# A change to a kernel

A Trainium2 kernel in raw Bass for eight cores. Each change is traced through the code before it is run; then its result is given, and at the end why.

## The inputs

From the reference program:

~~~python
kernel_name = 'mk_sandwich_d1_jaxref_1024_3c224f'
def setup_inputs(seed: int = 0):
    np.random.seed(seed)
    _w = jnp.asarray
    def _L0_attn_setup():
        import jax, jax.numpy as jnp
        import numpy as np
        D_MODEL = 1024
        NUM_HEADS = 16
        D_K = D_MODEL // NUM_HEADS
        key = jax.random.key(seed)
        ks = jax.random.split(key, 9)
        s = 1.0 / np.sqrt(D_MODEL)
        x = jax.random.normal(ks[0], (2, 2048, D_MODEL), dtype=jnp.float32)
        Wq = jax.random.uniform(ks[1], (D_MODEL, D_MODEL), jnp.float32, -s, s)
        bq = jax.random.uniform(ks[2], (D_MODEL,), jnp.float32, -s, s)
        Wk = jax.random.uniform(ks[3], (D_MODEL, D_MODEL), jnp.float32, -s, s)
        bk = jax.random.uniform(ks[4], (D_MODEL,), jnp.float32, -s, s)
        Wv = jax.random.uniform(ks[5], (D_MODEL, D_MODEL), jnp.float32, -s, s)
        bv = jax.random.uniform(ks[6], (D_MODEL,), jnp.float32, -s, s)
        Wo = jax.random.uniform(ks[7], (D_MODEL, D_MODEL), jnp.float32, -s, s)
        bo = jax.random.uniform(ks[8], (D_MODEL,), jnp.float32, -s, s)
        return {'x': x, 'Wq': Wq, 'bq': bq, 'Wk': Wk, 'bk': bk, 'Wv': Wv, 'bv': bv, 'Wo': Wo, 'bo': bo}
    _L0_attn_in = _L0_attn_setup()
    def _L0_ffn_setup():
        import jax, jax.numpy as jnp
        import numpy as np
        DIM = 1024
        HIDDEN = 3072
        SCALE = 1.0 / 127.0
        def _dequant(w_int, dtype):
            return w_int.astype(dtype) * jnp.asarray(SCALE, dtype)
        key = jax.random.key(seed)
        k_x, k_g, k_u, k_d = jax.random.split(key, 4)
        x = jax.random.normal(k_x, (4, 2048, DIM), dtype=jnp.float32)
        w_gate = jax.random.randint(k_g, (HIDDEN, DIM), -127, 128, dtype=jnp.int32)
        w_up = jax.random.randint(k_u, (HIDDEN, DIM), -127, 128, dtype=jnp.int32)
        w_down = jax.random.randint(k_d, (DIM, HIDDEN), -127, 128, dtype=jnp.int32)
        return {'x': x, 'w_gate': w_gate, 'w_up': w_up, 'w_down': w_down}
    _L0_ffn_in = _L0_ffn_setup()
    _d = {
        "L0_attn_x": _L0_attn_in["x"],
        "L0_attn_Wq": _L0_attn_in["Wq"],
        "L0_attn_bq": _L0_attn_in["bq"],
        "L0_attn_Wk": _L0_attn_in["Wk"],
        "L0_attn_bk": _L0_attn_in["bk"],
        "L0_attn_Wv": _L0_attn_in["Wv"],
        "L0_attn_bv": _L0_attn_in["bv"],
        "L0_attn_Wo": _L0_attn_in["Wo"],
        "L0_attn_bo": _L0_attn_in["bo"],
        "L0_ffn_w_gate": _L0_ffn_in["w_gate"],
        "L0_ffn_w_up": _L0_ffn_in["w_up"],
        "L0_ffn_w_down": _L0_ffn_in["w_down"],
    }
    _x0 = _d["L0_attn_x"]
    _d["L0_attn_x"] = jax.random.normal(jax.random.fold_in(jax.random.key(seed), 1), (32, 2048, 1024), dtype=_x0.dtype)
    del _x0
    return _d
~~~

## The kernel

This version passes the check below. Parts that the changes do not touch are left out, as marked.

~~~python
import contextlib
import numpy as np
import concourse.bass as bass
import concourse.mybir as mybir
from concourse.bass_utils import run_bass_kernel_spmd
F32 = mybir.dt.float32
BF16 = mybir.dt.bfloat16
I32 = mybir.dt.int32
AF = mybir.ActivationFunctionType
ALU = mybir.AluOpType
D = 1024
S = 2048
NSEQ = 4
FF = 3072
EPS = 1e-5
QSC = 1.0 / 127.0
NPAIR = 8
NHC = FF // 128
RING = 5
class Sem:
    def __init__(self, name):
        self.name = name
        self.count = 0
        self.handle = None
class Queues:
    def __init__(self):
        self.steps = {k: [] for k in ("sync", "tensor", "vector", "scalar", "gpsimd")}
        self.sems = []
        self.eng = {k: self.sem("q_" + k) for k in ("tensor", "vector", "scalar", "gpsimd")}
    def sem(self, name):
        s = Sem(name)
        self.sems.append(s)
        return s
    def put(self, engine, fn, after, sem=None, amt=1):
        toks = [t for t in after if t is not None]
        self.steps[engine].append((fn, toks, sem, amt))
        if sem is None:
            return None
        sem.count += amt
        return (sem, sem.count)
    def pe(self, fn, after=(), sig=False):
        return self.put("tensor", fn, after, self.eng["tensor"] if sig else None)
    def dve(self, fn, after=()):
        return self.put("vector", fn, after, self.eng["vector"])
    def act(self, fn, after=()):
        return self.put("scalar", fn, after, self.eng["scalar"])
    def pool(self, fn, after=()):
        return self.put("gpsimd", fn, after, self.eng["gpsimd"])
    def dma(self, fn, sem, after=(), engine="sync"):
        return self.put(engine, fn, after, sem, 16)
    def emit(self, nc, es):
        for s in self.sems:
            s.handle = es.enter_context(nc.semaphore(s.name))
        block = es.enter_context(nc.Block())
        def body_of(steps):
            def body(eng):
                held = {}
                for fn, toks, sem, amt in steps:
# ... lines 59 to 63 left out
                    if sem is not None:
                        inst.then_inc(sem.handle, amt)
            return body
        for name, opener in (("sync", block.sync), ("tensor", block.tensor),
# ... lines 68 to 70 left out
class Chunk:
    def __init__(self, go, units=()):
        self.go = go
        self.units = list(units)
def build_program(nseq=NSEQ):
    nblk = 4 * nseq
    nc = bass.Bass("TRN2", target_bir_lowering=False)
    dram = lambda n, shp, d, kind="Internal": nc.dram_tensor(n, shp, d, kind=kind).ap()
    X = dram("x", [nseq * S, D], F32, "ExternalInput")
    OUT = dram("out", [nseq * S, D], F32, "ExternalOutput")
    WSRC = {k: dram("w" + k, [4, 128, 2048], F32, "ExternalInput") for k in "kqvo"}
    WGU = dram("wgu", [NHC, 128, 2048], I32, "ExternalInput")
    WDN = dram("wdn", [128, NHC * D], I32, "ExternalInput")
    BKT = dram("bkt", [128, 8], F32, "ExternalInput")
    BQT = dram("bqt", [128, 8], F32, "ExternalInput")
    BV = dram("bv", [1, D], F32, "ExternalInput")
    BO = dram("bo", [1, D], F32, "ExternalInput")
    WBF = {k: dram("w" + k + "_bf", [4, 128, 2048], BF16) for k in "kqvo"}
    WGUB = dram("wgu_bf", [NHC, 128, 2048], BF16)
    KD = dram("k_d", [nseq * NPAIR, 128, S], BF16)
    VD = dram("v_d", [nseq * NPAIR, 128, 16 * 192], BF16)
    QD = dram("q_d", [nblk * NPAIR, 128, 512], BF16)
    X1D = dram("x1_d", [nseq * S, D], F32)
    es = contextlib.ExitStack()
    sb = lambda n, shp, d: es.enter_context(nc.sbuf_tensor(n, shp, d)).ap()
    wd_t = sb("wd_t", [128, NHC * D], BF16)
    ring = sb("ring", [128, RING * 2048], BF16)
# ... lines 98 to 102 left out
    KVW = 2048 + 512 + 16 * 192
    kv_t = sb("kv_t", [128, 2 * KVW], BF16)
    xin = sb("xin", [128, 2 * D], F32)
    lnb = sb("lnb", [128, 3 * D], BF16)
    xr = sb("xr", [128, 2 * D], F32)
# ... lines 108 to 123 left out
    NST = 6
# ... lines 125 to 128 left out
    ps = es.enter_context(nc.psum_tensor("ps", [128, 4096], F32)).ap()
# ... lines 130 to 139 left out
    q.dve(lambda e: e.memset(vst, 1.0))
    s_b = [q.sem("s_b%d" % i) for i in range(4)]
    t_bk = q.dma(lambda e: e.dma_start(out=bkt, in_=BKT), s_b[0])
    t_bq = q.dma(lambda e: e.dma_start(out=bqt, in_=BQT), s_b[1])
    cast_tok = {}
    def cast(key, dst, src):
        sem = q.sem("c_%s%d" % key)
        cast_tok[key] = q.dma(lambda e: e.dma_start(out=dst, in_=src), sem, engine="gpsimd")
    def cast_w(k, u):
        cast((k, u), WBF[k][u], WSRC[k][u])
    def cast_gu(u):
        cast(("g", u), WGUB[u], WGU[u])
    def cast_wd(u):
        c0, c1 = u * 2048, (u + 1) * 2048
        cast(("d", u), wd_t[:, c0:c1], WDN[:, c0:c1])
    def load_vo_bias():
        a = q.dma(lambda e: e.dma_start(out=bvb, in_=BV.broadcast_to([128, D])), s_b[2],
                  engine="gpsimd")
        b = q.dma(lambda e: e.dma_start(out=bob, in_=BO.broadcast_to([128, D])), s_b[3],
                  engine="gpsimd")
        return a, b
    s_ring = [q.sem("s_ring%d" % i) for i in range(RING)]
    unit_order = []
    unit_uses = {}
    unit_slot = {}
    unit_tok = {}
    slot_free = [None] * RING
    ring_state = {"loaded": 0, "released": 0}
    def load_units():
        while (ring_state["loaded"] < len(unit_order)
               and ring_state["loaded"] - ring_state["released"] < RING):
            k = ring_state["loaded"]
            key = unit_order[k]
            slot = k % RING
            kind, _, u = key
            src = WGUB[u] if kind == "g" else WBF[kind][u]
            unit_slot[key] = slot
            unit_tok[key] = q.dma(
                lambda e, slot=slot, src=src: e.dma_start(
                    out=ring[:, slot * 2048:(slot + 1) * 2048], in_=src),
                s_ring[slot], [slot_free[slot], cast_tok[(kind, u)]])
            ring_state["loaded"] += 1
    def unit_ap(key):
        s0 = unit_slot[key] * 2048
        return ring[:, s0:s0 + 2048]
    def unit_done(key, tok):
        unit_uses[key] -= 1
        if unit_uses[key] == 0:
            slot_free[unit_slot[key]] = tok
            ring_state["released"] += 1
            load_units()
    bank_free = [[] for _ in range(8)]
    fill = {"banks": [6, 7], "i": 0}
    def next_bank():
        b = fill["banks"][fill["i"] % len(fill["banks"])]
        fill["i"] += 1
        return b
    bg = []
    def pump(n):
        for _ in range(n):
            if not bg:
                return
            task = bg.pop(0)
            if next(task["gen"], None) is None:
                task["done"] = True
            else:
                bg.insert(min(1, len(bg)), task)
    def start_task(gen):
        task = {"gen": gen, "done": False}
        bg.append(task)
        return task
    def ensure(task):
        stuck = 0
        while not task["done"]:
            made = next(task["gen"], None)
            if made is None:
                task["done"] = True
                bg.remove(task)
            stuck = 0 if made else stuck + 1
            assert stuck < 4, "a task waits for a tile that is still held"
    st_i = {"n": 0}
    st_free = [None] * NST
    def stats(src, after):
        k = st_i["n"] % NST
        st_i["n"] += 1
        b0 = bst[:, 12 * k:12 * k + 6]
        b1 = bst[:, 12 * k + 6:12 * k + 12]
        ball = bst[:, 12 * k:12 * k + 12].rearrange("p (g x) -> p g x", x=6)
        m2 = mv[:, 2 * k:2 * k + 2]
        q.dve(lambda e: e.bn_stats(b0, src[:, 0:512]), list(after) + [st_free[k]])
        t = q.dve(lambda e: e.bn_stats(b1, src[:, 512:1024]))
        t = q.dve(lambda e: e.bn_aggr(m2, ball), [t])
        return k, t
    def rstd(k, t, scale):
        v = mv[:, 2 * k + 1:2 * k + 2]
        ve = rs[:, 2 * k:2 * k + 1]
        r = rs[:, 2 * k + 1:2 * k + 2]
        t = q.pool(lambda e: e.tensor_scalar(ve, v, scale, EPS, ALU.mult, ALU.add), [t, t_nh])
        return q.pool(lambda e: e.tensor_tensor(r, ve, nhalf, ALU.pow), [t])
# ... lines 239 to 242 left out
    lnb_sets = {1: [0, 1, 2], 3: [1, 2]}
    def lnb_slot(which):
        free = [sl for sl in lnb_sets[which] if not lnb_held[sl]]
        return free[0] if free else None
    def apply_ln(k, t, src, sl):
        lnb_held[sl] = True
        dst = lnb[:, sl * D:(sl + 1) * D]
        t = q.dve(lambda e: e.tensor_scalar(dst, src, mean_of(k), rstd_of(k),
                                            ALU.subtract, ALU.mult), [t, lnb_free[sl]])
        return t
    s_xin = [q.sem("s_xin%d" % i) for i in range(2)]
    xin_free = [None, None]
    ln1_res = {}
    def ln1_task(blk, t4):
        n = 4 * blk + t4
        sl = n % 2
        if t4 >= 2:
            ensure(ln1_tasks[blk][t4 - 2])
        xs = xin[:, sl * D:(sl + 1) * D]
        row = 128 * n
        tl = q.dma(lambda e: e.dma_start(out=xs, in_=X[row:row + 128, :]), s_xin[sl],
                   [xin_free[sl]])
        yield 1
        k, t = stats(xs, [tl])
        t = rstd(k, t, 1.0)
        yield 1
        while lnb_slot(1) is None or (t4 > 0 and not ln1_tasks[blk][t4 - 1]["done"]):
            yield 0
        lsl = lnb_slot(1)
        t = apply_ln(k, t, xs, lsl)
        xin_free[sl] = t
        st_free[k] = t
        ln1_res[(blk, t4)] = (lsl, t)
    fm_free = {}
    def transpose_chunk(get, dst, t4, fm_tok, on_scalar):
        def go():
            lsl, tin = get()
            b = next_bank()
            for c in range(8):
                o = ps_bf[:, 1024 * b + 128 * c:1024 * b + 128 * (c + 1)]
                i = lnb[:, lsl * D + 128 * c:lsl * D + 128 * (c + 1)]
                tp = q.pe(lambda e, o=o, i=i: e.transpose(o, i, ident),
                          [tin, t_id] + bank_free[b] if c == 0 else (), sig=(c == 7))
            lnb_free[lsl] = tp
            lnb_held[lsl] = False
            src = ps_bf[:, 1024 * b:1024 * (b + 1)].rearrange("p (c t) -> p c t", t=128)
            out = dst.rearrange("p (c t) -> p c t", t=512)[:, :, 128 * t4:128 * (t4 + 1)]
            w = [tp] + fm_free.get(id(dst), [])
            if on_scalar:
                te = q.act(lambda e: e.activation(out, src, AF.Copy), w)
            else:
                te = q.dve(lambda e: e.tensor_copy(out, src), w)
            bank_free[b] = [te]
            fm_tok.append(te)
        return Chunk(go)
# ... lines 298 to 304 left out
    ln1_tok = {}
    for blk in range(nblk):
        ln1_tok[blk] = []
# ... lines 308 to 312 left out
    def t1_chunk(blk, t4, tasks):
        def get():
            ensure(tasks[t4])
            return ln1_res[(blk, t4)]
        return transpose_chunk(get, ln1_fm[blk], t4, ln1_tok[blk], True)
    def kq_chunk(kind, blk, oc):
        key = (kind, blk, oc // 2)
        def go():
            b = next_bank()
            w = unit_ap(key)
            fm = ln1_fm[blk]
            for di in range(8):
                o0 = (oc % 2) * 1024 + di * 128
                tp = q.pe(lambda e, o0=o0, di=di: e.matmul(
                    bank(b), w[:, o0:o0 + 128], fm[:, di * 512:(di + 1) * 512],
                    start=(di == 0), stop=(di == 7)),
                    [unit_tok[key]] + ln1_tok[blk] + bank_free[b] if di == 0 else (),
                    sig=(di == 7))
            unit_done(key, tp)
            if kind == "q" and oc == 7:
                fm_free[id(fm)] = [tp]
                if 1 <= blk <= 3:
                    h_gate.append(tp)
            sl = kst_n["n"] % 2
            kst_n["n"] += 1
            dst = kst[:, sl * 512:(sl + 1) * 512]
            bias = (bkt if kind == "k" else bqt)[:, oc:oc + 1]
            te = q.act(lambda e: e.activation(dst, bank(b), AF.Identity, bias=bias),
                       [tp, kst_tok[sl], t_bk, t_bq])
            bank_free[b] = [te]
            s, g = blk // 4, blk % 4
            if kind == "k":
                d = KD[s * NPAIR + oc][:, g * 512:(g + 1) * 512]
            else:
                d = QD[blk * NPAIR + oc]
            kst_tok[sl] = q.dma(lambda e: e.dma_start(out=d, in_=dst), s_kst[sl], [te])
        return Chunk(go, [key])
    def v_chunk(blk, n, t4):
        keys = [("v", blk, 2 * n), ("v", blk, 2 * n + 1)]
        def go():
            b = next_bank()
            fm = ln1_fm[blk]
            for di in range(8):
                w = unit_ap(keys[di // 4])
                d0 = (di % 4) * 512
                tp = q.pe(lambda e, w=w, d0=d0, di=di: e.matmul(
                    bank(b), fm[:, di * 512 + t4 * 128:di * 512 + (t4 + 1) * 128],
                    w[:, d0:d0 + 512], start=(di == 0), stop=(di == 7)),
                    [unit_tok[keys[0]], unit_tok[keys[1]]] + ln1_tok[blk] + bank_free[b]
                    if di == 0 else (), sig=(di == 7))
            unit_done(keys[0], tp)
            unit_done(keys[1], tp)
            sl = vst_n["n"] % 2
            vst_n["n"] += 1
            dst = vst[:, sl * 768:(sl + 1) * 768]
            heads = lambda a: a.rearrange("p (j x c) -> p j x c", x=2, c=64)
            dh = dst.rearrange("p (j x c) -> p j x c", x=3, c=64)[:, :, 0:3:2, :]
            te = q.dve(lambda e: e.tensor_tensor(
                dh, heads(bank(b)), heads(bvb[:, n * 512:(n + 1) * 512]), ALU.add),
                [tp, vst_tok[sl], t_bv[0]])
            bank_free[b] = [te]
            s, kt = blk // 4, 4 * (blk % 4) + t4
            p0 = s * NPAIR + 4 * n
            d = VD[p0:p0 + 4, :, kt * 192:(kt + 1) * 192].rearrange("j p c -> p j c")
            vst_tok[sl] = q.dma(lambda e: e.dma_start(
                out=d, in_=dst.rearrange("p (j c) -> p j c", c=192)), s_vst[sl], [te])
        return Chunk(go, keys)
    def kv_chunks(blk):
        return ([kq_chunk("k", blk, oc) for oc in range(8)]
                + [v_chunk(blk, n, t4) for n in range(2) for t4 in range(4)])
    def q_chunks(blk):
        return [kq_chunk("q", blk, oc) for oc in range(8)]
    s_xr = [q.sem("s_xr%d" % i) for i in range(2)]
    s_x1s = [q.sem("s_x1s%d" % i) for i in range(2)]
    xr_free = [[], []]
    of_free = [None] * 3
    of_task = [None] * 3
    of_slot = {}
    of_n = {"n": 0}
    def of_take(who):
        sl = of_n["n"] % 3
        of_n["n"] += 1
        if of_task[sl] is not None:
            ensure(of_task[sl])
        of_slot[who] = sl
    def of_ap(who):
        sl = of_slot[who]
        return of_t[:, sl * D:(sl + 1) * D]
    x1_stored = {}
    lno_res = {}
    ln3_tok = {}
    o_tok = {}
    mrk_tok = {}
    def lno_task(blk, t4):
        n = 4 * blk + t4
        sl = n % 2
        if t4 >= 2:
            ensure(lno_tasks[(blk, t4 - 2)])
        osl = of_slot[("o", blk, t4)]
        ot = of_ap(("o", blk, t4))
        xs = xr[:, sl * D:(sl + 1) * D]
        row = 128 * n
        mr = mrk[:, n % 16:n % 16 + 1]
        tl = q.dma(lambda e: e.dma_start(out=xs, in_=X[row:row + 128, :]), s_xr[sl],
                   xr_free[sl])
        k, t = stats(ot, o_tok[(blk, t4)])
        t = rstd(k, t, 1.0)
        mrk_tok[(blk, t4)] = q.pool(
            lambda e: e.tensor_tensor(mr, mean_of(k), rstd_of(k), ALU.mult), [t])
        yield 1
        t = q.dve(lambda e: e.scalar_tensor_tensor(xs, ot, rstd_of(k), xs, ALU.mult, ALU.add),
                  [t, tl])
        of_free[osl] = t
        st_free[k] = mrk_tok[(blk, t4)]
        ts = q.dma(lambda e: e.dma_start(out=X1D[row:row + 128, :], in_=xs), s_x1s[sl], [t])
        x1_stored[(blk, t4)] = ts
        yield 1
        k3, t = stats(xs, [t])
        t = rstd(k3, t, 1.0)
        yield 1
        while lnb_slot(3) is None or (t4 > 0 and not lno_tasks[(blk, t4 - 1)]["done"]):
            yield 0
        lsl = lnb_slot(3)
        t = apply_ln(k3, t, xs, lsl)
        st_free[k3] = t
        xr_free[sl] = [ts, t]
        lno_res[(blk, t4)] = (lsl, t)
    lno_tasks = {}
    def o_chunk(blk, t4, n):
        keys = [("o", blk, 2 * n), ("o", blk, 2 * n + 1)]
        def go():
            if t4 == 0 and n == 0:
                for task in norm_tasks[blk]:
                    ensure(task)
            b = next_bank()
            for di in range(8):
                w = unit_ap(keys[di // 4])
                d0 = (di % 4) * 512
                tp = q.pe(lambda e, w=w, d0=d0, di=di: e.matmul(
                    bank(b), attn_t[:, di * 512 + t4 * 128:di * 512 + (t4 + 1) * 128],
                    w[:, d0:d0 + 512], start=(di == 0), stop=(di == 7)),
                    [unit_tok[keys[0]], unit_tok[keys[1]]] + attn_tok[blk] + bank_free[b]
                    if di == 0 else (), sig=(di == 7))
            unit_done(keys[0], tp)
            unit_done(keys[1], tp)
            if t4 == 3 and n == 1:
                attn_free.append(tp)
            who = ("o", blk, t4)
            if n == 0:
                of_take(who)
            dst = of_ap(who)[:, n * 512:(n + 1) * 512]
            te = q.dve(lambda e: e.tensor_tensor(dst, bank(b), bob[:, n * 512:(n + 1) * 512],
                                                 ALU.add), [tp, t_bv[1], of_free[of_slot[who]]])
            bank_free[b] = [te]
            o_tok.setdefault((blk, t4), []).append(te)
            if n == 1:
                lno_tasks[(blk, t4)] = start_task(lno_task(blk, t4))
                of_task[of_slot[who]] = lno_tasks[(blk, t4)]
        return Chunk(go, keys)
    def t3_chunk(blk, t4):
        def get():
            ensure(lno_tasks[(blk, t4)])
            return lno_res[(blk, t4)]
        ln3_tok.setdefault(blk, [])
        return transpose_chunk(get, ln3_t, t4, ln3_tok[blk], False)
# ... lines 478 to 482 left out
    def gu_chunk(blk, hc, which):
        key = ("g", blk, hc)
        def go():
            b = next_bank()
            w = unit_ap(key)
            for di in range(8):
                o0 = which * 1024 + di * 128
                tp = q.pe(lambda e, o0=o0, di=di: e.matmul(
                    bank(b), w[:, o0:o0 + 128], ln3_t[:, di * 512:(di + 1) * 512],
                    start=(di == 0), stop=(di == 7)),
                    [unit_tok[key]] + ln3_tok[blk] + bank_free[b] if di == 0 else (),
                    sig=(di == 7))
            unit_done(key, tp)
            sl = hc % 2
            th = th_t[:, sl * 512:(sl + 1) * 512]
            if which == 0:
                tt = q.act(lambda e: e.activation(th, bank(b), AF.Tanh, scale=0.5 * QSC),
                           [tp, th_free[sl]])
                t1 = q.dve(lambda e: e.scalar_tensor_tensor(
                    t1_t, th, 1.0, bank(b), ALU.add, ALU.mult), [tt, t1_free[0]])
                th_free[sl] = t1
                bank_free[b] = [t1]
                gate["t1"] = t1
            else:
                dst = h_t[:, hc * 512:(hc + 1) * 512]
                te = q.dve(lambda e: e.scalar_tensor_tensor(
                    dst, t1_t, 0.5 * QSC * QSC, bank(b), ALU.mult, ALU.mult),
                    [tp, gate["t1"]] + h_gate + h_free)
                t1_free[0] = te
                bank_free[b] = [te]
                h_tok[blk] = te
                if hc == NHC - 1:
                    fm_free[id(ln3_t)] = [tp]
        return Chunk(go, [key])
    def gu_chunks(blk):
        return [gu_chunk(blk, hc, which) for hc in range(NHC) for which in range(2)]
    s_xf = [q.sem("s_xf%d" % i) for i in range(2)]
# ... lines 520 to 524 left out
    def fin_task(blk, t4):
        n = 4 * blk + t4
        sl = n % 2
        fsl = of_slot[("f", blk, t4)]
        ft = of_ap(("f", blk, t4))
        xs = xf[:, sl * D:(sl + 1) * D]
        row = 128 * n
# ... lines 532 to 538 left out
        tm = q.pool(lambda e: e.tensor_tensor(m, m, r4, ALU.mult), [t])
        tm = q.pool(lambda e: e.tensor_tensor(m, m, mr, ALU.add), [tm, mrk_tok[(blk, t4)]])
        yield 1
        t = q.dve(lambda e: e.scalar_tensor_tensor(xs, ft, r4, xs, ALU.mult, ALU.add),
                  [t, xf_tok[(blk, t4)]])
        of_free[fsl] = t
        yield 1
        t = q.dve(lambda e: e.tensor_scalar(xs, xs, m, None, ALU.subtract), [t, tm])
        st_free[k] = t
        xf_free[sl] = q.dma(lambda e: e.dma_start(out=OUT[row:row + 128, :], in_=xs),
                            s_out[sl], [t])
    def d_chunks(blk, t4):
        state = {}
        def piece(n, third):
            def go():
                sl = (4 * blk + t4) % 2
                if third == 0:
                    state["b"] = next_bank()
                    if n == 0:
                        if (blk, t4 - 2) in fin_tasks:
                            ensure(fin_tasks[(blk, t4 - 2)])
                        of_take(("f", blk, t4))
                        row = 128 * (4 * blk + t4)
                        xs = xf[:, sl * D:(sl + 1) * D]
                        xf_tok[(blk, t4)] = q.dma(
                            lambda e: e.dma_start(out=xs, in_=X1D[row:row + 128, :]),
                            s_xf[sl], [xf_free[sl], x1_stored[(blk, t4)]])
                b = state["b"]
                for hc in range(8 * third, 8 * third + 8):
                    tp = q.pe(lambda e, hc=hc: e.matmul(
                        bank(b), h_t[:, hc * 512 + t4 * 128:hc * 512 + (t4 + 1) * 128],
                        wd_t[:, hc * D + n * 512:hc * D + (n + 1) * 512],
                        start=(hc == 0), stop=(hc == NHC - 1)),
                        [h_tok[blk]] + [cast_tok[("d", i)] for i in range(12)] + bank_free[b]
                        if hc == 0 else (), sig=(hc == NHC - 1))
                if third == 2:
                    if t4 == 3 and n == 1:
                        h_free[:] = [tp]
                    who = ("f", blk, t4)
                    dst = of_ap(who)[:, n * 512:(n + 1) * 512]
                    te = q.act(lambda e: e.activation(dst, bank(b), AF.Copy),
                               [tp, of_free[of_slot[who]]])
                    bank_free[b] = [te]
                    f_tok.setdefault((blk, t4), []).append(te)
                    if n == 1:
                        fin_tasks[(blk, t4)] = start_task(fin_task(blk, t4))
                        of_task[of_slot[who]] = fin_tasks[(blk, t4)]
            return Chunk(go)
        return [piece(n, third) for n in range(2) for third in range(3)]
    s_kv = [q.sem("s_kv%d" % i) for i in range(2)]
    kv_free = [None, None]
    kv_tok = {}
    attn_tok = {}
    attn_free = []
    norm_tasks = {}
    npairs = nblk * NPAIR
    s_tok = [[], []]
    e_free = [None] * 4
    exp_tok = {}
    pv_free = {"a": [], "b": []}
    on_free = [None]
    def kv_load(P):
        if P >= npairs:
            return
        blk, pr = P // NPAIR, P % NPAIR
        sl = P % 2
        base = sl * KVW
        src = (blk // 4) * NPAIR + pr
        w = [kv_free[sl]] + kst_tok + vst_tok
        q.dma(lambda e: e.dma_start(out=kv_t[:, base:base + 2048], in_=KD[src]), s_kv[sl], w)
        q.dma(lambda e: e.dma_start(out=kv_t[:, base + 2048:base + 2560],
                                    in_=QD[blk * NPAIR + pr]), s_kv[sl])
        kv_tok[P] = q.dma(lambda e: e.dma_start(out=kv_t[:, base + 2560:base + KVW],
                                                in_=VD[src]), s_kv[sl])
    def qk_step(i):
        P = i // 8
        base = (P % 2) * KVW
        for j in range(2):
            kt = 2 * (i % 8) + j
            for hd in range(2):
                lo, hi = 64 * hd, 64 * hd + 64
                tp = q.pe(lambda e, lo=lo, hi=hi, kt=kt, j=j, hd=hd: e.matmul(
                    bank(2 * j + hd), kv_t[lo:hi, base + kt * 128:base + (kt + 1) * 128],
                    kv_t[lo:hi, base + 2048:base + 2560], start=True, stop=True),
                    [kv_tok[P]] + s_tok[j] if hd == 0 else (), sig=(hd == 1))
            sl = (2 * i + j) % 4
            te = q.act(lambda e, j=j, sl=sl: e.activation(
                e_t[:, sl * 1024:(sl + 1) * 1024], ps[:, 1024 * j:1024 * (j + 1)],
                AF.Exp, scale=0.125), [tp, e_free[sl]])
            s_tok[j] = [te]
            exp_tok[2 * i + j] = (sl, te)
    def pv_step(i):
        P = i // 8
# ... lines 632 to 650 left out
    def epilogue(P, tp):
        blk, pr = P // NPAIR, P % NPAIR
# ... lines 653 to 664 left out
        def norm():
            yield 1
            for c in range(4):
                d = dn_t[:, c * 128:(c + 1) * 128]
                t = q.dve(lambda e, d=d: e.reciprocal(d, d), [ta, tb])
                yield 1
            t = q.dve(lambda e: e.tensor_tensor(
                attn_t[:, pr * 512:(pr + 1) * 512], on_t, dn_t, ALU.mult), [t] + attn_free)
            on_free[0] = t
            attn_tok.setdefault(blk, []).append(t)
        norm_tasks.setdefault(blk, []).append(start_task(norm()))
    ln1_tasks = {}
    def t1_list(blk):
        ln1_tasks[blk] = [None] * 4
        return [t1_chunk(blk, t4, ln1_tasks[blk]) for t4 in range(4)]
    def interleave(*lists):
        out = []
        for group in lists:
            out += group
        return out
    pro = []
    for blk in range(4):
        pro.append((blk, t1_list(blk) + kv_chunks(blk) + (q_chunks(0) if blk == 0 else [])))
    ngap = 128
    phases = []
    for b in range(nblk):
        dl = [d_chunks(b - 2, t) for t in range(4)] if 2 <= b and b - 2 < nblk - 5 else None
        ol = [[o_chunk(b - 1, t, n) for n in range(2)] for t in range(4)] if b >= 1 else None
        nb = b + 4 if b + 4 < nblk else None
        t1 = t1_list(nb) if nb is not None else []
        front = []
        if dl:
            front += dl[0]
        if ol:
            for t in range(4):
                front += ol[t]
                front += t1[t:t + 1]
                if dl and t in (1, 2):
                    front += dl[1][3 * (t - 1):3 * t]
        else:
            front += t1
        rest = []
        t3 = [t3_chunk(b - 1, t) for t in range(4)] if b >= 1 else []
        rest += t3
        if dl:
            rest += dl[2] + dl[3]
        if b == 0:
            for blk in range(1, 4):
                rest += q_chunks(blk)
        if nb is not None:
            rest += kv_chunks(nb) + q_chunks(nb)
        tail = gu_chunks(b - 1) if b >= 1 else []
        if b >= nblk - 4 and b >= 1:
            for t in range(4):
                tail = tail + d_chunks(b - 1, t)
        place = {}
        def lay(chunks, g0, g1):
            for k, c in enumerate(chunks):
                place.setdefault(g0 + k * (g1 - g0) // len(chunks), []).append(c)
        nt = len(tail)
        nf = len(front)
        lay(front, 0, min(nf, ngap))
        if rest:
            lay(rest, min(nf, ngap - nt - len(rest)), ngap - nt) if ngap - nt > nf else lay(
                rest, nf, nf + len(rest))
        if tail:
            lay(tail, ngap - nt, ngap)
        phases.append((nb, place))
    last = nblk - 1
    post = [o_chunk(last, t, n) for t in range(4) for n in range(2)]
    post += [t3_chunk(last, t) for t in range(4)]
    post += gu_chunks(last)
    for t in range(4):
        post += d_chunks(last, t)
    def note_units(chunks):
        for c in chunks:
            for key in c.units:
                if key not in unit_uses:
                    unit_uses[key] = 0
                    unit_order.append(key)
                unit_uses[key] += 1
    for _, chunks in pro:
        note_units(chunks)
    for _, place in phases:
        for g in sorted(place):
            note_units(place[g])
    note_units(post)
    for u in range(4):
        cast_w("k", u)
    for u in range(4):
        cast_w("v", u)
    t_bv = load_vo_bias()
    for u in range(4):
        cast_w("q", u)
    for u in range(4):
        cast_w("o", u)
    gu_casts = [(cast_gu, u) for u in range(NHC)]
    wd_casts = [(cast_wd, u) for u in range(12)]
    for u in range(8):
        gu_casts[u][0](gu_casts[u][1])
    late_casts = gu_casts[8:] + wd_casts
    fill["banks"] = [6, 7, 4, 5, 0, 1, 2, 3]
    for blk, chunks in pro:
        for t4 in range(4):
            ln1_tasks[blk][t4] = start_task(ln1_task(blk, t4))
        for t4 in range(4):
            chunks[t4].go()
        if blk == 0:
            load_units()
        for c in chunks[4:]:
            c.go()
            pump(1)
    for f, u in late_casts[:16]:
        f(u)
    late_casts = late_casts[16:]
    fill["banks"] = [6, 7]
    lnb_sets[1] = [0]
    pv_free["a"] = list(bank_free[4])
    pv_free["b"] = list(bank_free[5])
    s_tok[0] = bank_free[0] + bank_free[1]
    s_tok[1] = bank_free[2] + bank_free[3]
    kv_load(0)
    kv_load(1)
    qk_step(0)
    for b in range(nblk):
        nb, place = phases[b]
        if nb is not None:
            for t4 in range(4):
                ln1_tasks[nb][t4] = start_task(ln1_task(nb, t4))
        for ss in range(64):
            i = 64 * b + ss
            if i + 1 < 64 * nblk:
                qk_step(i + 1)
            for part in range(2):
                if part == 1:
                    pv_step(i)
                gap = 2 * ss + part
                for c in place.get(gap, []):
                    c.go()
                if late_casts and gap % 4 == 0:
                    f, u = late_casts.pop(0)
                    f(u)
                pump(2)
    fill["banks"] = [6, 7, 0, 1, 2, 3]
    for j in range(2):
        bank_free[2 * j] = list(s_tok[j])
        bank_free[2 * j + 1] = list(s_tok[j])
    for c in post:
        c.go()
        pump(2)
    while bg:
        pump(1)
    q.put("sync", lambda e: e.nop(), [xf_free[0], xf_free[1]])
    q.emit(nc, es)
    es.close()
    return nc
def host_maps(x, Wq, bq, Wk, bk, Wv, bv, Wo, bo, w_gate, w_up, w_down, ncores=8, nseq=NSEQ):
    f = lambda a: np.asarray(a, dtype=np.float32)
# ... lines 823 to 825 left out
    def row_units(w):
        return c(f(w).reshape(2, 4, 128, 2, 512).transpose(3, 0, 2, 1, 4).reshape(4, 128, 2048))
    g = np.asarray(w_gate, dtype=np.int32).reshape(NHC, 128, 8, 128).transpose(0, 3, 2, 1)
    u = np.asarray(w_up, dtype=np.int32).reshape(NHC, 128, 8, 128).transpose(0, 3, 2, 1)
    gu = c(np.stack([g, u], axis=2).reshape(NHC, 128, 2048))
# ... lines 831 to 844 left out
_NC_CACHE = None
def kernel(L0_attn_x, L0_attn_Wq, L0_attn_bq, L0_attn_Wk, L0_attn_bk,
# ... lines 847 to 849 left out
    if _NC_CACHE is None:
        _NC_CACHE = build_program()
# ... lines 852 to 859 left out
~~~

## The check

Each version is built for the chip and then run in the instruction-level simulator with its race detector on. The run must end, and the outputs must be finite and agree with the reference within bounds. A version can fail by a data race, a semaphore race, a deadlock, NaN or inf, wrong values, a read of memory that it has not written, or a refusal by the build. The simulator fills memory that was never written with NaN and refuses most reads of bytes that still belong to an earlier tile.

## Change 1, to the kernel above

~~~diff
--- before.py
+++ after.py
@@ -145,13 +145,30 @@
     def cast(key, dst, src):
         sem = q.sem("c_%s%d" % key)
         cast_tok[key] = q.dma(lambda e: e.dma_start(out=dst, in_=src), sem, engine="gpsimd")
+    res_col = {"k": 0, "v": 4 * 2048, "q": 8 * 2048}
+    res_tok = {}
+    res_done = []
     def cast_w(k, u):
         cast((k, u), WBF[k][u], WSRC[k][u])
+    def cast_resident(k, u):
+        c0 = res_col[k] + u * 2048
+        sem = q.sem("r_%s%d" % (k, u))
+        res_tok[(k, u)] = q.dma(lambda e: e.dma_start(out=wd_t[:, c0:c0 + 2048],
+                                                      in_=WSRC[k][u]), sem, engine="gpsimd")
+    def park(k, u):
+        c0 = res_col[k] + u * 2048
+        sem = q.sem("c_%s%d" % (k, u))
+        cast_tok[(k, u)] = q.dma(lambda e: e.dma_start(out=WBF[k][u],
+                                                       in_=wd_t[:, c0:c0 + 2048]),
+                                 sem, [res_tok[(k, u)]])
     def cast_gu(u):
         cast(("g", u), WGUB[u], WGU[u])
     def cast_wd(u):
         c0, c1 = u * 2048, (u + 1) * 2048
-        cast(("d", u), wd_t[:, c0:c1], WDN[:, c0:c1])
+        sem = q.sem("c_d%d" % u)
+        cast_tok[("d", u)] = q.dma(
+            lambda e: e.dma_start(out=wd_t[:, c0:c1], in_=WDN[:, c0:c1]), sem,
+            res_done + [cast_tok[(k, i)] for k in "kvq" for i in range(4)], engine="gpsimd")
     def load_vo_bias():
         a = q.dma(lambda e: e.dma_start(out=bvb, in_=BV.broadcast_to([128, D])), s_b[2],
                   engine="gpsimd")
@@ -179,10 +196,19 @@
                     out=ring[:, slot * 2048:(slot + 1) * 2048], in_=src),
                 s_ring[slot], [slot_free[slot], cast_tok[(kind, u)]])
             ring_state["loaded"] += 1
+    resident = lambda key: key[0] in res_col and key[1] <= 4
     def unit_ap(key):
+        if resident(key):
+            c0 = res_col[key[0]] + key[2] * 2048
+            return wd_t[:, c0:c0 + 2048]
         s0 = unit_slot[key] * 2048
         return ring[:, s0:s0 + 2048]
+    def unit_ready(key):
+        return res_tok[(key[0], key[2])] if resident(key) else unit_tok[key]
     def unit_done(key, tok):
+        if resident(key):
+            res_done[:] = [tok]
+            return
         unit_uses[key] -= 1
         if unit_uses[key] == 0:
             slot_free[unit_slot[key]] = tok
@@ -208,15 +234,15 @@
         task = {"gen": gen, "done": False}
         bg.append(task)
         return task
+    def advance(task):
+        made = next(task["gen"], None)
+        if made is None:
+            task["done"] = True
+            bg.remove(task)
+        return made != 0
     def ensure(task):
-        stuck = 0
         while not task["done"]:
-            made = next(task["gen"], None)
-            if made is None:
-                task["done"] = True
-                bg.remove(task)
-            stuck = 0 if made else stuck + 1
-            assert stuck < 4, "a task waits for a tile that is still held"
+            assert advance(task), "a task waits for a tile that is still held"
     st_i = {"n": 0}
     st_free = [None] * NST
     def stats(src, after):
@@ -252,18 +278,23 @@
         return t
     s_xin = [q.sem("s_xin%d" % i) for i in range(2)]
     xin_free = [None, None]
+    xin_tok = {}
     ln1_res = {}
+    def xin_load(n):
+        if n >= 4 * nblk:
+            return
+        sl = n % 2
+        row = 128 * n
+        xin_tok[n] = q.dma(lambda e: e.dma_start(out=xin[:, sl * D:(sl + 1) * D],
+                                                 in_=X[row:row + 128, :]), s_xin[sl],
+                           [xin_free[sl]])
     def ln1_task(blk, t4):
         n = 4 * blk + t4
         sl = n % 2
         if t4 >= 2:
             ensure(ln1_tasks[blk][t4 - 2])
         xs = xin[:, sl * D:(sl + 1) * D]
-        row = 128 * n
-        tl = q.dma(lambda e: e.dma_start(out=xs, in_=X[row:row + 128, :]), s_xin[sl],
-                   [xin_free[sl]])
-        yield 1
-        k, t = stats(xs, [tl])
+        k, t = stats(xs, [xin_tok[n]])
         t = rstd(k, t, 1.0)
         yield 1
         while lnb_slot(1) is None or (t4 > 0 and not ln1_tasks[blk][t4 - 1]["done"]):
@@ -273,6 +304,7 @@
         xin_free[sl] = t
         st_free[k] = t
         ln1_res[(blk, t4)] = (lsl, t)
+        xin_load(n + 2)
     fm_free = {}
     def transpose_chunk(get, dst, t4, fm_tok, on_scalar):
         def go():
@@ -326,7 +358,7 @@
                 tp = q.pe(lambda e, o0=o0, di=di: e.matmul(
                     bank(b), w[:, o0:o0 + 128], fm[:, di * 512:(di + 1) * 512],
                     start=(di == 0), stop=(di == 7)),
-                    [unit_tok[key]] + ln1_tok[blk] + bank_free[b] if di == 0 else (),
+                    [unit_ready(key)] + ln1_tok[blk] + bank_free[b] if di == 0 else (),
                     sig=(di == 7))
             unit_done(key, tp)
             if kind == "q" and oc == 7:
@@ -358,7 +390,7 @@
                 tp = q.pe(lambda e, w=w, d0=d0, di=di: e.matmul(
                     bank(b), fm[:, di * 512 + t4 * 128:di * 512 + (t4 + 1) * 128],
                     w[:, d0:d0 + 512], start=(di == 0), stop=(di == 7)),
-                    [unit_tok[keys[0]], unit_tok[keys[1]]] + ln1_tok[blk] + bank_free[b]
+                    [unit_ready(keys[0]), unit_ready(keys[1])] + ln1_tok[blk] + bank_free[b]
                     if di == 0 else (), sig=(di == 7))
             unit_done(keys[0], tp)
             unit_done(keys[1], tp)
@@ -377,23 +409,31 @@
             vst_tok[sl] = q.dma(lambda e: e.dma_start(
                 out=d, in_=dst.rearrange("p (j c) -> p j c", c=192)), s_vst[sl], [te])
         return Chunk(go, keys)
-    def kv_chunks(blk):
-        return ([kq_chunk("k", blk, oc) for oc in range(8)]
-                + [v_chunk(blk, n, t4) for n in range(2) for t4 in range(4)])
+    def v_chunks(blk):
+        return [v_chunk(blk, n, t4) for n in range(2) for t4 in range(4)]
+    def k_chunks(blk):
+        return [kq_chunk("k", blk, oc) for oc in range(8)]
     def q_chunks(blk):
         return [kq_chunk("q", blk, oc) for oc in range(8)]
+    def kvq_chunks(blk):
+        kq, v = k_chunks(blk) + q_chunks(blk), v_chunks(blk)
+        return [c for i in range(8) for c in (kq[2 * i], v[i], kq[2 * i + 1])]
+    def kv_chunks(blk):
+        return [c for pair in zip(k_chunks(blk), v_chunks(blk)) for c in pair]
     s_xr = [q.sem("s_xr%d" % i) for i in range(2)]
     s_x1s = [q.sem("s_x1s%d" % i) for i in range(2)]
     xr_free = [[], []]
     of_free = [None] * 3
     of_task = [None] * 3
+    of_busy = [False] * 3
     of_slot = {}
     of_n = {"n": 0}
     def of_take(who):
         sl = of_n["n"] % 3
         of_n["n"] += 1
-        if of_task[sl] is not None:
-            ensure(of_task[sl])
+        while of_busy[sl]:
+            assert advance(of_task[sl]), "a norm cannot go on"
+        of_busy[sl] = True
         of_slot[who] = sl
     def of_ap(who):
         sl = of_slot[who]
@@ -403,6 +443,15 @@
     ln3_tok = {}
     o_tok = {}
     mrk_tok = {}
+    xr_tok = {}
+    def xr_load(n):
+        if n >= 4 * nblk:
+            return
+        sl = n % 2
+        row = 128 * n
+        xr_tok[n] = q.dma(lambda e: e.dma_start(out=xr[:, sl * D:(sl + 1) * D],
+                                                in_=X[row:row + 128, :]), s_xr[sl],
+                          xr_free[sl])
     def lno_task(blk, t4):
         n = 4 * blk + t4
         sl = n % 2
@@ -413,8 +462,7 @@
         xs = xr[:, sl * D:(sl + 1) * D]
         row = 128 * n
         mr = mrk[:, n % 16:n % 16 + 1]
-        tl = q.dma(lambda e: e.dma_start(out=xs, in_=X[row:row + 128, :]), s_xr[sl],
-                   xr_free[sl])
+        tl = xr_tok[n]
         k, t = stats(ot, o_tok[(blk, t4)])
         t = rstd(k, t, 1.0)
         mrk_tok[(blk, t4)] = q.pool(
@@ -423,6 +471,7 @@
         t = q.dve(lambda e: e.scalar_tensor_tensor(xs, ot, rstd_of(k), xs, ALU.mult, ALU.add),
                   [t, tl])
         of_free[osl] = t
+        of_busy[osl] = False
         st_free[k] = mrk_tok[(blk, t4)]
         ts = q.dma(lambda e: e.dma_start(out=X1D[row:row + 128, :], in_=xs), s_x1s[sl], [t])
         x1_stored[(blk, t4)] = ts
@@ -437,6 +486,8 @@
         st_free[k3] = t
         xr_free[sl] = [ts, t]
         lno_res[(blk, t4)] = (lsl, t)
+        yield 1
+        xr_load(n + 2)
     lno_tasks = {}
     def o_chunk(blk, t4, n):
         keys = [("o", blk, 2 * n), ("o", blk, 2 * n + 1)]
@@ -451,7 +502,7 @@
                 tp = q.pe(lambda e, w=w, d0=d0, di=di: e.matmul(
                     bank(b), attn_t[:, di * 512 + t4 * 128:di * 512 + (t4 + 1) * 128],
                     w[:, d0:d0 + 512], start=(di == 0), stop=(di == 7)),
-                    [unit_tok[keys[0]], unit_tok[keys[1]]] + attn_tok[blk] + bank_free[b]
+                    [unit_ready(keys[0]), unit_ready(keys[1])] + attn_tok[blk] + bank_free[b]
                     if di == 0 else (), sig=(di == 7))
             unit_done(keys[0], tp)
             unit_done(keys[1], tp)
@@ -490,7 +541,7 @@
                 tp = q.pe(lambda e, o0=o0, di=di: e.matmul(
                     bank(b), w[:, o0:o0 + 128], ln3_t[:, di * 512:(di + 1) * 512],
                     start=(di == 0), stop=(di == 7)),
-                    [unit_tok[key]] + ln3_tok[blk] + bank_free[b] if di == 0 else (),
+                    [unit_ready(key)] + ln3_tok[blk] + bank_free[b] if di == 0 else (),
                     sig=(di == 7))
             unit_done(key, tp)
             sl = hc % 2
@@ -542,6 +593,7 @@
         t = q.dve(lambda e: e.scalar_tensor_tensor(xs, ft, r4, xs, ALU.mult, ALU.add),
                   [t, xf_tok[(blk, t4)]])
         of_free[fsl] = t
+        of_busy[fsl] = False
         yield 1
         t = q.dve(lambda e: e.tensor_scalar(xs, xs, m, None, ALU.subtract), [t, tm])
         st_free[k] = t
@@ -677,61 +729,70 @@
     def t1_list(blk):
         ln1_tasks[blk] = [None] * 4
         return [t1_chunk(blk, t4, ln1_tasks[blk]) for t4 in range(4)]
-    def interleave(*lists):
-        out = []
-        for group in lists:
-            out += group
+    def spread(into, extra, lo, hi):
+        out = list(into)
+        for k in reversed(range(len(extra))):
+            out.insert(lo + (k + 1) * (hi - lo) // len(extra), extra[k])
         return out
-    pro = []
-    for blk in range(4):
-        pro.append((blk, t1_list(blk) + kv_chunks(blk) + (q_chunks(0) if blk == 0 else [])))
+    pro = t1_list(0) + kv_chunks(0)
+    for blk in range(1, 4):
+        pro = spread(pro, t1_list(blk), len(pro) - 8, len(pro))
+        if blk == 1:
+            pro += q_chunks(0)
+        pro += kv_chunks(blk)
+    pro_end = q_chunks(1)
     ngap = 128
     phases = []
     for b in range(nblk):
-        dl = [d_chunks(b - 2, t) for t in range(4)] if 2 <= b and b - 2 < nblk - 5 else None
-        ol = [[o_chunk(b - 1, t, n) for n in range(2)] for t in range(4)] if b >= 1 else None
-        nb = b + 4 if b + 4 < nblk else None
-        t1 = t1_list(nb) if nb is not None else []
-        front = []
-        if dl:
-            front += dl[0]
-        if ol:
-            for t in range(4):
-                front += ol[t]
-                front += t1[t:t + 1]
-                if dl and t in (1, 2):
-                    front += dl[1][3 * (t - 1):3 * t]
-        else:
-            front += t1
-        rest = []
-        t3 = [t3_chunk(b - 1, t) for t in range(4)] if b >= 1 else []
-        rest += t3
-        if dl:
-            rest += dl[2] + dl[3]
-        if b == 0:
-            for blk in range(1, 4):
-                rest += q_chunks(blk)
-        if nb is not None:
-            rest += kv_chunks(nb) + q_chunks(nb)
-        tail = gu_chunks(b - 1) if b >= 1 else []
-        if b >= nblk - 4 and b >= 1:
-            for t in range(4):
-                tail = tail + d_chunks(b - 1, t)
+        late = b >= nblk - 4
         place = {}
         def lay(chunks, g0, g1):
             for k, c in enumerate(chunks):
                 place.setdefault(g0 + k * (g1 - g0) // len(chunks), []).append(c)
-        nt = len(tail)
-        nf = len(front)
-        lay(front, 0, min(nf, ngap))
-        if rest:
-            lay(rest, min(nf, ngap - nt - len(rest)), ngap - nt) if ngap - nt > nf else lay(
-                rest, nf, nf + len(rest))
-        if tail:
-            lay(tail, ngap - nt, ngap)
-        phases.append((nb, place))
+        nt1 = b + 5
+        gu = gu_chunks(b - 1) if b >= 1 else []
+        if b == 0:
+            if nblk > 4:
+                lay(t1_list(4), 2, 10)
+                lay(kvq_chunks(4), 10, 80)
+            rest = q_chunks(2) + q_chunks(3)
+            lay(rest, 80, ngap - 4)
+        else:
+            front = []
+            dl = [d_chunks(b - 2, t) for t in range(4)] if b >= 2 else None
+            ol = [[o_chunk(b - 1, t, n) for n in range(2)] for t in range(4)]
+            t3 = [t3_chunk(b - 1, t) for t in range(4)]
+            if dl:
+                front += dl[0]
+            for t in range(4):
+                front += ol[t]
+                if dl and t in (1, 2):
+                    front += dl[1][3 * (t - 1):3 * t]
+            rest = []
+            if dl:
+                rest += dl[2] + dl[3]
+            if b + 4 < nblk:
+                rest += kvq_chunks(b + 4)
+            if rest:
+                rest = spread(rest, t3, 4, len(rest))
+            else:
+                rest = t3
+            nf, ng = len(front), len(gu)
+            g1 = ngap - ng
+            if not late:
+                lay(front, 0, nf)
+                lay(rest, nf, g1)
+                lay(gu, g1, ngap)
+            else:
+                every = front + rest + gu
+                lay(every, 0, ngap)
+        if 5 <= nt1 < nblk:
+            lay(t1_list(nt1), 88, ngap)
+        phases.append(place)
     last = nblk - 1
-    post = [o_chunk(last, t, n) for t in range(4) for n in range(2)]
+    post = []
+    for t in range(4):
+        post += [o_chunk(last, t, n) for n in range(2)] + d_chunks(last - 1, t)
     post += [t3_chunk(last, t) for t in range(4)]
     post += gu_chunks(last)
     for t in range(4):
@@ -739,58 +800,61 @@
     def note_units(chunks):
         for c in chunks:
             for key in c.units:
+                if resident(key):
+                    continue
                 if key not in unit_uses:
                     unit_uses[key] = 0
                     unit_order.append(key)
                 unit_uses[key] += 1
-    for _, chunks in pro:
-        note_units(chunks)
-    for _, place in phases:
+    for place in phases:
         for g in sorted(place):
             note_units(place[g])
     note_units(post)
+    def ln1_start(blk):
+        for t4 in range(4):
+            ln1_tasks[blk][t4] = start_task(ln1_task(blk, t4))
+    fill["banks"] = [6, 7, 4, 5, 0, 1, 2, 3]
+    xin_load(0)
+    xin_load(1)
     for u in range(4):
-        cast_w("k", u)
-    for u in range(4):
-        cast_w("v", u)
+        cast_resident("k", u)
+    ln1_start(0)
+    for t4 in range(2):
+        ensure(ln1_tasks[0][t4])
     t_bv = load_vo_bias()
     for u in range(4):
-        cast_w("q", u)
+        cast_resident("v", u)
+    for t4 in range(2):
+        pro.pop(0).go()
+        ensure(ln1_tasks[0][t4 + 2])
     for u in range(4):
-        cast_w("o", u)
-    gu_casts = [(cast_gu, u) for u in range(NHC)]
-    wd_casts = [(cast_wd, u) for u in range(12)]
-    for u in range(8):
-        gu_casts[u][0](gu_casts[u][1])
-    late_casts = gu_casts[8:] + wd_casts
-    fill["banks"] = [6, 7, 4, 5, 0, 1, 2, 3]
-    for blk, chunks in pro:
-        for t4 in range(4):
-            ln1_tasks[blk][t4] = start_task(ln1_task(blk, t4))
-        for t4 in range(4):
-            chunks[t4].go()
-        if blk == 0:
-            load_units()
-        for c in chunks[4:]:
-            c.go()
-            pump(1)
-    for f, u in late_casts[:16]:
-        f(u)
-    late_casts = late_casts[16:]
+        cast_resident("q", u)
+    for n, c in enumerate(pro):
+        if n in (2, 30, 50):
+            ln1_start(1 + (2, 30, 50).index(n))
+        c.go()
+        pump(1)
+    kv_load(0)
+    kv_load(1)
+    lnb_sets[1] = [0]
+    if nblk > 4:
+        ln1_start(4)
+    for c in pro_end:
+        c.go()
+        pump(1)
+    for k in "kvq":
+        for u in range(4):
+            park(k, u)
+    late_casts = ([(cast_w, ("o", u)) for u in range(4)]
+                  + [(cast_gu, (u,)) for u in range(NHC)] + [(cast_wd, (u,)) for u in range(12)])
     fill["banks"] = [6, 7]
-    lnb_sets[1] = [0]
     pv_free["a"] = list(bank_free[4])
     pv_free["b"] = list(bank_free[5])
     s_tok[0] = bank_free[0] + bank_free[1]
     s_tok[1] = bank_free[2] + bank_free[3]
-    kv_load(0)
-    kv_load(1)
     qk_step(0)
     for b in range(nblk):
-        nb, place = phases[b]
-        if nb is not None:
-            for t4 in range(4):
-                ln1_tasks[nb][t4] = start_task(ln1_task(nb, t4))
+        place = phases[b]
         for ss in range(64):
             i = 64 * b + ss
             if i + 1 < 64 * nblk:
@@ -799,11 +863,17 @@
                 if part == 1:
                     pv_step(i)
                 gap = 2 * ss + part
+                if gap == 76 and 5 <= b + 5 < nblk:
+                    ln1_start(b + 5)
+                if b == 0 and gap == 100:
+                    load_units()
+                    xr_load(0)
+                    xr_load(1)
+                if late_casts and (gap % 6 == 0 if b else gap < 4 or gap % 6 == 0):
+                    f, args = late_casts.pop(0)
+                    f(*args)
                 for c in place.get(gap, []):
                     c.go()
-                if late_casts and gap % 4 == 0:
-                    f, u = late_casts.pop(0)
-                    f(u)
                 pump(2)
     fill["banks"] = [6, 7, 0, 1, 2, 3]
     for j in range(2):
~~~

### Trace

1. Hunks, in diff order.
 - `cast_resident`, `park`, `res_tok`, `res_done`: k, v, q weights are cast into `wd_t` columns 0 to 24575 and copied from there to `WBF`. `cast_wd` gets waits.
 - `resident`, `unit_ap`, `unit_ready`, `unit_done`: keys of blocks 0 to 4 in k, v, q bypass `ring`.
 - `advance`/`ensure`: any `yield 0` now asserts.
 - `xin_load`, `xin_tok`: the `xin` load moves ahead by two tiles.
 - kq, v, o and gu chunks wait on `unit_ready`.
 - `kvq_chunks`, `kv_chunks`: k, v, q chunks interleave.
 - `of_busy`, `of_take`: the slot of `of_t` frees earlier.
 - `xr_load`, `xr_tok`: the same shift for `xr`.
 - `spread`, `pro`, `pro_end`, phases, `post`: new order of chunks.
 - `note_units` skips resident keys. The start code, late casts, `load_units()` at gap 100 and ln1 starts at gap 76 are new.

2. `wd_t` reuse. `wd_t` is `NHC * D` = 24576 columns, and 12 units of 2048 fill it exactly. Could a w_down cast overwrite weights still read? Late casts are 4 + 24 + 12 = 40. Phase 0 pops at gaps 0, 1, 2, 3, 6, ..., 126, which is 25. Phase 1 pops gu 21 to 23 at gaps 0, 6, 12, then wd at 18 to 84. Block 4's chunks sit at gaps 10 to 79 and q chunks of blocks 2 and 3 end before 124, all in phase 0. So `res_done` then holds the last resident matmul's token, and the Trainium skill's TensorE page says matmuls complete in program order. The parks' reads are covered by `cast_tok[(k, i)] for k in "kvq"`. `d_chunks(0)` first runs in phase 2, after all 12 tokens exist. Closed.

3. Casts before loads. `load_units()` at gap 100 loads five units: four of kind "o", cast at gaps 0 to 3, then one "k", parked. gu 0 to 23 are cast by gap 12 of phase 1, while `gu_chunks(0)` start at 128 - 48 = 80. No missing key.

4. Layer-norm tasks. Does `ensure` assert on `yield 0`? Block 0: tasks 0 and 1 take `lnb` slots 0 and 1; t1 chunk 0 frees slot 0 before task 2, and chunk 1 frees slot 1 before task 3. `pump` alternates only the first two entries, so task t4 starts after t4 - 2 has ended. Starts at n = 2, 30, 50 come after the previous block's t1 chunks (the third block's t1 entries end at index 49). `lnb_sets[1] = [0]` leaves slots 1 and 2 to the other norm. `advance` returns `made != 0`, and None counts as progress. No assertion found.

5. `xin` and `xr` prefetch. `xin_load(n + 2)` comes after `xin_free[sl] = t`, and task n + 2 ensures n or, across blocks, comes after it. `xr_load(n + 2)` comes after `xr_free[sl] = [ts, t]`, so it waits for the X1D store and the apply. The first loads are explicit. Both orders hold.

6. `of_t`. In phase b the takes are f0, o0, o1, f1, o2, o3 on slots 0, 1, 2, 0, 1, 2. When o2 takes slot 1, `of_task[1]` is the lno task of o0; two steps clear `of_busy`, and `of_free` carries the reader's token. Neither step is a `yield 0`. The take for dl[3] meets o2's task, whose predecessor t4 = 0 can finish in a free slot. Closed.

7. The ring. The load rule is
 `ring_state["loaded"] - ring_state["released"] < RING` with `slot = k % RING`, and the DMA waits on `slot_free[slot]`. This counts releases but picks the slot by position, so it is sound only if units are released in the order loaded. Does the new chunk order keep that? Before, all k chunks preceded all v chunks, then q; units ended in order. Now
 `for c in (kq[2 * i], v[i], kq[2 * i + 1])` gives k0 v0 k1, k2 v1 k3, k4 v2 k5, k6 v3 k7, and so on. `v_chunk` for n = 0 (i = 0 to 3) uses v units 0 and 1 four times each, while each k unit is finished within one i.

8. Phase 1 by hand. Block `b + 4` = 5 is not resident (`key[1] <= 4`). `unit_order` starts: 0 to 3 = o units of block 0; 4 = k0; 5 = v0; 6 = v1; 7 = k1; 8 = k2; 9 = k3; 10 = q0; 11 = v2; 12 = v3. The t3 chunks spread in between carry no units.
 - gap 100 of phase 0: positions 0 to 4 go to slots 0 to 4.
 - o_chunk t4 = 3, n = 0 releases 0 and 1: positions 5 (v0) and 6 (v1) load into slots 0 and 1.
 - o_chunk t4 = 3, n = 1 releases 2 and 3: positions 7 and 8 load into slots 2 and 3. loaded 9, released 4.
 - i = 0: chunk oc 1 finishes k0, released 5: position 9 loads into slot 4, k0's own. Correct.
 - i = 1: chunk oc 3 finishes k1 (position 7, slot 2), released 6. loaded is 10 and 10 - 6 = 4 < 5, so position 10 (q0) loads into slot 10 % 5 = 0. Slot 0 holds v0, whose uses so far are two of four.

9. Is that write held back by anything? Its waits are `[slot_free[slot], cast_tok[(kind, u)]]`. `slot_free[0]` is still the token of o unit 0's last matmul, since v0 has not been released; `cast_tok[("q", 0)]` is the park, long finished. Neither orders the DMA after `v_chunk(5, 0, 2)` or `v_chunk(5, 0, 3)`, which come later on the tensor queue and read `ring[:, 0:2048]` through `unit_ap(keys[0])`. Their waits name `unit_tok` of v0, the older value of `s_ring[0]`, so they are not ordered after the new load either. Write and read of the same 2048 columns have no order.

10. Could a place on the sync queue hide it? The load is put on "sync" inside `unit_done`, before the issue of the kst store of the same chunk, and everything ahead of it depends on chunks already passed. It can issue while the tensor queue goes on to i = 2. Holding it until i = 3 has ended would need a token that is not in its list. At i = 2, k2's release puts position 11 into slot 1, over v1, in the same way. Every later nonresident block has the same pattern of k units released under held v units.

11. Would it be a semaphore race instead? `s_ring[0]` gets another 16 from the q0 load. Ahead of that load on the in-order sync queue is the vst store of i = 0, which waits for an evacuation after the matmul that waited for v0. So v0's increments were all in before q0's start, and the older wait was already satisfied. The memory conflict is the first fault, and the values would be wrong besides, with q weights read as v weights.

12. Remaining places. `kv_load(0)` before `pro_end` waits on `kst_tok + vst_tok`, which cover K and V of four blocks and Q of block 0. The bodies of `pv_step`, `epilogue`, `body` and part of `fin_task` are partly left out; the finding needs none of them. o and gu units still release in order.

13. Weighing. The build should go through, since no assertion or missing key was found. Phases before block 5's chunks look ordered. From the second k pair of block 5 on, a ring load lands on weights still to be read, on every schedule without an ordering edge. The race detector should report this before output values are compared. Forecast: a data race on `ring`.

Verdict before the run: it fails with a data race (chance of passing: 4 in 100).

### Result

The version failed with a data race.

~~~text
RaceCondition: Single-core race (core 0)
READ(ring) without proper synchronization with prior op WRITE(ring) that updates s_ring0 to 48, but this READ only waited on s_ring0 >= 32. The prior op is SDMA packets on HWDGE queue of SP (qSPDynamicHW) engines 0,1,2,3,4,5,6,7,8,9,10,11,12,13,14,15 (#216 on engine 0).
Prior Instruction I-485 :  SP DMACopy out=[dt.bfloat16@ring_set:[[10240, 128], [1, 2048]]] in=[dt.bfloat16@wq_bf_set:[[2048, 128], [1, 2048]]] queue=qSPDynamicHW mode=Copy oob_is_err=True cce_op=AluOpType.bypass single_packet=False ant_dge_precooked=True  update:S[s_ring0]+=16
Current Instruction I-5563 :  PE Matmult out=[dt.float32@ps_set+3584:[[4096, 128], [1, 512]]] in=[dt.bfloat16@ring_set:[[10240, 128], [1, 512]], dt.bfloat16@ln1_t_set+256:[[4096, 128], [1, 128]]] start_tensor_calc=True stop_tensor_calc=False tile_size=(128, 128) tile_position=(0, 0) 
~~~

## Trying a fix

Steps 8 and 9 found it: I-485 loads q0 (s_ring0 48) over v0 (32), which I-5563, t4 = 2, reads. Slots must come from released units. The same slip: in late phases `norm` writes `attn_t` before `o_chunk` has appended its last reader to `attn_free`.

~~~diff
--- before.py
+++ after.py
@@ -183,4 +183,5 @@
     slot_free = [None] * RING
     ring_state = {"loaded": 0, "released": 0}
+    ring_open = list(range(RING))
     def load_units():
         while (ring_state["loaded"] < len(unit_order)
@@ -188,5 +189,5 @@
             k = ring_state["loaded"]
             key = unit_order[k]
-            slot = k % RING
+            slot = ring_open.pop(0)
             kind, _, u = key
             src = WGUB[u] if kind == "g" else WBF[kind][u]
@@ -213,4 +214,5 @@
         if unit_uses[key] == 0:
             slot_free[unit_slot[key]] = tok
+            ring_open.append(unit_slot[key])
             ring_state["released"] += 1
             load_units()
@@ -721,4 +723,6 @@
                 t = q.dve(lambda e, d=d: e.reciprocal(d, d), [ta, tb])
                 yield 1
+            while len(attn_free) < blk:
+                yield 0
             t = q.dve(lambda e: e.tensor_tensor(
                 attn_t[:, pr * 512:(pr + 1) * 512], on_t, dn_t, ALU.mult), [t] + attn_free)
~~~

Each load now takes a released slot and waits for its last matmul; the count of held units stays at most 5, so a slot is always open. In phase 12 the last o chunk sits at gap 28, before the next epilogue, likely at gap 31, so the stalled norm finishes in time. The risk is an `ensure` on a stalled norm in the left-out epilogue lines, or another hidden race in later phases. Chance of passing: 80 in 100.

The patched version passed the check.

The run confirms that the patched version passes the check; it was not run on a chip. The free list cures the ring fault, adds no entry to a load's list of waits and keeps the interleaved order. The first five loads take slots never used before, so they wait for no matmul. The `norm` hunk was not run alone, so its need rests on counted gaps. It gives up `norm` running ahead of the last `o_chunk` of the block before, and a stalled `norm` takes `pump` steps from other tasks. The word "likely" at gap 31 marks a guess at the left-out lines of `pv_step`, since no printed line calls `epilogue`. The flat statement that `norm` writes `attn_t` too early in late phases rests on the same guess.

## Why change 1 failed

A slot chosen by load position and admitted by a count of releases is sound only if, while loads remain, units are released in load order. The printed `load_units` and `unit_done` give that rule, and the message bears it out. All k, then all v, then all q chunks protected these lines before the change.

A second rule comes from the code alone: a list of reader tokens protects `attn_t` only if the last reader was queued before the list is read.

A chip would be harmed: no semaphore holds the load behind the later v matmuls, which can read q weights.

The trace in hindsight. The forecast of the trace was right, and steps 7 to 9 decided it. The result settles step 11's doubt: the data race on `ring` is what is reported. The overwrite of v1 in step 10 was not run separately.

Step 6 is false in "in phase b the takes are f0, o0, o1, f1, o2, o3 on slots 0, 1, 2, 0, 1, 2". Phase 1 makes four takes, so phase 2 starts on slot 1 and runs 1, 2, 0, 1, 2, 0; each later such phase makes eight takes, so the start shifts again. The three-apart pairing of o2 with o0 still holds.

The trace did not weigh `attn_free` against the spread layout of the late phases. No run shows that hazard by itself; the patched version passed with both repairs in place.

To carry over. When chunks that share a position-indexed ring are reordered, list the units in load order and in release order; if a later unit can be released while an earlier one is held, a release counter can admit a load over the held slot, so check which token that load waits on.
